# A change to a kernel

A Trainium2 kernel in raw Bass. Each change is traced through the code before it is run; then its result is given, and at the end why.

## The inputs

From the reference program:

~~~python
kernel_name = 'mk_cond_seq_d4_seqx_r8_e497c7'
~~~

The reference program's inputs, by name, type and shape:

~~~text
x: float32 [4, 256, 128]
cond_1024: float32 [4, 128]
mask_BxSxSx11_ik0: int32 [4, 256, 256, 11]
L0_cond_W_mod: float32 [128, 768]
L0_cond_b_mod: float32 [768]
L0_cond_W_qkv: float32 [128, 3072]
L0_cond_W_out: float32 [1024, 128]
L0_cond_b_out: float32 [128]
L0_cond_W1: float32 [128, 512]
L0_cond_b1: float32 [512]
L0_cond_W2: float32 [512, 128]
L0_cond_b2: float32 [128]
L1_cond_W_self: float32 [128, 256]
L1_cond_b_self: float32 [128]
L1_cond_w_bias: float32 [11]
L1_cond_b_bias: float32 []
L1_cond_Wq: float32 [2, 128, 128]
L1_cond_bq: float32 [2, 128]
L1_cond_Wk: float32 [2, 128, 128]
L1_cond_bk: float32 [2, 128]
L1_cond_Wout: float32 [2, 16, 8, 128]
L1_cond_bout: float32 [2, 128]
L2_cond_ln_g: float32 [128]
L2_cond_ln_b: float32 [128]
L2_cond_Wg: float32 [128, 128]
L2_cond_bg: float32 [128]
L2_cond_Wb: float32 [128, 128]
L2_cond_bb: float32 [128]
L2_cond_Wqkv: float32 [384, 128]
L2_cond_bqkv: float32 [384]
L2_cond_Wp: float32 [128, 128]
L2_cond_bp: float32 [128]
L2_cond_W1: float32 [512, 128]
L2_cond_b1: float32 [512]
L2_cond_W2: float32 [128, 512]
L2_cond_b2: float32 [128]
L3_cond_Wqkv: float32 [128, 384]
L3_cond_Wproj: float32 [128, 128]
L3_cond_bproj: float32 [128]
L3_cond_W1: float32 [128, 512]
L3_cond_b1: float32 [512]
L3_cond_W2: float32 [512, 128]
L3_cond_b2: float32 [128]
L3_cond_g1: float32 [128]
L3_cond_be1: float32 [128]
L3_cond_g2: float32 [128]
L3_cond_be2: float32 [128]
L3_cond_Wada: float32 [128, 768]
L3_cond_bada: float32 [768]
~~~

## The kernel

This version passes the check below. Parts that the changes do not touch are left out, as marked.

~~~python
import math
from contextlib import ExitStack
import concourse.bass as bass
from concourse import mybir
ALU = mybir.AluOpType
ACT = mybir.ActivationFunctionType
AX_X = mybir.AxisListType.X
F32 = mybir.dt.float32
BF16 = mybir.dt.bfloat16
I32 = mybir.dt.int32
B, T, D = 4, 256, 128
ROOMS = 2
H_ROOMS = 3
NT = T // 128
H = 16
DH0 = 64
DH = D // H
FF = 512
FC = FF // 128
NG, NL = 20, 11
NEG = -9000000000000000.0
MASKED = -1.0e30
EPS = 1e-5
# ... lines 24 to 27 left out
VEC_COLS = dict(mods=14, b_out0=1, b2_0=1, b1_0=4, b_self=1, bq1=2, bk1=2, bout1=2,
# ... lines 29 to 39 left out
VEC_AT, VEC_N = columns(VEC_COLS)
(SC0A, SH0A, G0A, GB0A, SC0B, SH0B, G0B, GB0B, SC2, SH2, G2, GB2,
 SC3A, SH3A, G3A, GB3A, SC3B, SH3B, G3B, GB3B) = range(20)
MODS = 20
GH = 4
GROUPS = H // GH
ST_LAG = GH + 2
PV_LAG = ST_LAG + 2
O_LAG = PV_LAG + 1
STEPS = H + O_LAG + 1
PT_RING = 3
EXP_LN_SET = "natural_log_exp_and_others"
GELU_SET = "gelu_and_others"
PARTS = 3
SLOTS = PARTS * PARTS
HEADS_PER_O = {0: 2, 2: 4, 3: 4}
EXP_SCALE = {0: float(DH0) ** -0.5, 2: 1.0, 3: float(DH) ** -0.5}
L1_UNITS = 2 * NT
L1_LAG = 5
ATTENTIONS = [(layer, b) for layer in (0, 2, 3) for b in range(B)]
HEAVY = [phase for layer, b in ATTENTIONS for phase in ([("gv", b)] if layer == 0 else []) + [("attention", layer, b)]]
def before(layer, b):
    return [("norm", "0a", b)] if layer == 0 else [("norm", f"{layer}a", b), ("qkv", layer, b)]
def after(layer, b):
    return {0: [("norm", "0b", b), ("mlp", 0, b), ("layer1", b)], 2: [("norm", "2b", b)],
            3: [("norm", "3b", b), ("mlp", 3, b)]}[layer]
LIGHT = before(0, 0) + before(0, 1) + [("edges", b) for b in range(B)]
for _n, _a in enumerate(ATTENTIONS):
    LIGHT += before(*ATTENTIONS[_n + ROOMS]) if _n + ROOMS < len(ATTENTIONS) else []
    LIGHT += [("project", *_a)] + after(*_a)
TICKS = dict(norm=6, edges=8, gv=H // 2 + NT + 1, attention=2 * STEPS, project=2, mlp=4, layer1=7 + L1_UNITS + L1_LAG + 1, qkv=5)
STACK_TICKS = 22
LIGHT_TICKS = 1
U_BASE = {a: H * n for n, a in enumerate(ATTENTIONS)}
G_BASE = {a: GROUPS * n for n, a in enumerate(ATTENTIONS)}
O_BASE = {a: sum(H // HEADS_PER_O[x[0]] for x in ATTENTIONS[:n]) for n, a in enumerate(ATTENTIONS)}
NORMS = [p for p in LIGHT if p[0] == "norm"]
NORMS_TO_H = [p for p in NORMS if p[1] != "2b"]
X_UPDATES = [p for p in LIGHT if p[0] in ("project", "mlp", "layer1") or p[:2] == ("norm", "2b")]
QKVS = [p for p in LIGHT if p[0] == "qkv"]
MLPS = [p for p in LIGHT if p[0] == "mlp"]
def x_before(phase):
    earlier = [p for p in LIGHT[:LIGHT.index(phase)] if p in X_UPDATES and p[-1] == phase[-1]]
    return X_UPDATES.index(earlier[-1]) + 1 if earlier else 0
def x_after(*phase):
    return X_UPDATES.index(phase) + 1
def h_after(name, b):
    return NORMS_TO_H.index(("norm", name, b)) + 1
def mT_step_of(group):
    return GH * (group + 1) + 1
SCORE_TICKS = 2 * mT_step_of(GROUPS - 1)
def schedule():
    order, ticks, ended = [], {}, {}
    step = 0
    def tick(phase):
        order.append(phase)
        ticks[phase] = ticks.get(phase, 0) + 1
        if ticks[phase] == TICKS[phase[0]]:
            ended[phase] = step
    def can_start(phase):
        name, *args = phase
        if name == "gv":
            return ("norm", "0a", *args) in ended
        if name == "attention":
            layer, b = args
            n = ATTENTIONS.index((layer, b))
            if n >= ROOMS and ("project", *ATTENTIONS[n - ROOMS]) not in ended:
                return False
            return ticks.get(("gv", b), 0) >= 2 if layer == 0 else ended.get(("qkv", layer, b), step) + STACK_TICKS <= step
        if name == "project":
            return ("attention", *args) in ended
        if name == "norm" and args[0] == "0a":
            return args[1] < H_ROOMS or ("attention", 0, args[1] - H_ROOMS) in ended
        if name == "qkv":
            return ticks.get(("attention", *ATTENTIONS[ATTENTIONS.index(tuple(args)) - ROOMS]), 0) > SCORE_TICKS
        return True
    while len(ended) < len(HEAVY) + len(LIGHT):
        last = None
        for phase in HEAVY:
            if phase not in ended and (phase in ticks or (can_start(phase) and (
                    last is None or last[0] == "gv" or ticks.get(last, 0) > SCORE_TICKS))):
                tick(phase)
            last = phase
        for _ in range(LIGHT_TICKS):
            phase = next((p for p in LIGHT if p not in ended), None)
            if phase and (phase in ticks or can_start(phase)):
                tick(phase)
        step += 1
    return order
def walk(phases):
    going = {}
    for phase in SCHEDULE:
        if phase not in going:
            name, *args = phase
            going[phase] = phases[name](*args) if name in phases else iter(())
        next(going[phase], None)
def mT_step(i):
    return next((g for g in range(GROUPS) if mT_step_of(g) == i), None)
SCHEDULE = schedule()
def s_plan():
    plan = []
    def gv(b):
        for n in range(H // 2):
            plan.append(("G", n, b))
            yield
        for t in range(NT):
            plan.extend([("V by act", t, b), ("V by dve", t, b)])
            yield
    def attention(*a):
        for i in range(STEPS):
            if i < H:
                plan.append(("s", U_BASE[a] + i))
            if mT_step(i) is not None:
                plan.append(("mT", G_BASE[a] + mT_step(i)))
            yield
            yield
    walk(dict(gv=gv, attention=attention))
    return plan
S_PLAN = s_plan()
S_BANK_OF = {key: n % 2 for n, key in enumerate(S_PLAN)}
# ... lines 160 to 162 left out
def work_plan():
    plan = []
    def norm(name, b):
        plan.append(("tok", name, b))
        for _ in range(4):
            yield
        plan.append(("fm", name, b))
        yield
    def project(layer, b):
        plan.append(("proj", layer, b))
        yield
    def mlp(layer, b):
        plan.extend(("ff", layer, c, b) for c in range(2))
        yield
        yield
        plan.append(("y", layer, b))
        yield
    def layer1(b):
        plan.append(("nz", b))
        yield
        yield
        plan.append(("sf", b))
        yield
        yield
        plan.extend([("q1", b), ("k1", b)])
        yield
        plan.append(("v1", b))
        yield
        yield
        for i in range(L1_UNITS + L1_LAG):
            if 0 <= i - 5 < L1_UNITS:
                plan.append(("y1", i - 5, b))
            if i < L1_UNITS:
                plan.append(("s1", i, b))
            if 0 <= i - 4 < L1_UNITS:
                plan.append(("wT", i - 4, b))
            yield
    def qkv(layer, b):
        plan.extend([("qk", layer, b), ("v", layer, b)])
        yield
    walk(dict(norm=norm, project=project, mlp=mlp, layer1=layer1, qkv=qkv))
    return {key: n for n, key in enumerate(plan)}
WORK = work_plan()
def cond_seq_kernel(nc, x_t, adj, w0, wqk0, w1, w2, w3, wp2, wproj3, vecs, rows, out_t):
    with ExitStack() as ctx:
        def sb(name, shape, dt=F32):
            return ctx.enter_context(nc.sbuf_tensor(name, shape, dt))
        def sem(name):
            return ctx.enter_context(nc.semaphore(name))
# ... lines 212 to 287 left out
        psum = ctx.enter_context(nc.psum_tensor("psum", [128, 8, 512], F32))
        S_BANK, ST_BANK, O_BANK, W_BANK = 0, 2, 4, 6
        scratch = nc.dram_tensor("scratch", [ROOMS, PARTS, 2, D, T], BF16).ap()
# ... lines 291 to 306 left out
            def _(sp):
                sp.dma_start(vec[:], vecs).then_inc(weights_in, 16)
                sp.dma_start(w0s[:], w0).then_inc(weights_in, 16)
                sp.dma_start(wqk0s, wqk0).then_inc(weights_in, 16)
                sp.dma_start(w1s[:], w1).then_inc(weights_in, 16)
                sp.dma_start(w2s[:], w2).then_inc(weights_in, 16)
                sp.dma_start(w3s[:], w3).then_inc(weights_in, 16)
                sp.dma_start(bv2[:], rows[0:1, 0:D].broadcast_to([128, D])).then_inc(weights_in, 16)
                sp.dma_start(wbias[:], rows[0:1, D:D + NL + 1].broadcast_to([128, NL + 1])).then_inc(weights_in, 16)
                sp.wait_ge(pads_zero, 2)
                for src, dst in ((wp2, wpad[2]), (wproj3, wpad[3])):
                    by_j = src.rearrange("(g j d) n -> j d g n", g=4, j=4)
                    for j in range(4):
                        sp.dma_start(dst[32 * j:32 * j + DH, :, :], by_j[j]).then_inc(weights_in, 16)
                sp.wait_ge(weights_in, 16 * 16)
# ... lines 322 to 364 left out
            def _(act):
                act.wait_ge(weights_in, 16 * 16)
                nc.scalar.activation(silu[:, 0, :], col(0, "cond", 0, B), ACT.Exp, scale=-1.0).then_inc(act_exp_c, 1)
                for n in range(4):
                    act.wait_ge(a0_full, n + 1)
                    nc.scalar.copy(a0[:, 4 * n:4 * n + 4, :], psum[:, n % 2, :]).then_inc(a0_free, 1)
            @block.vector
            def _(dve):
                done = [0]
                def step(ins):
                    done[0] += 1
                    ins.then_inc(setup_step, 1)
                    dve.wait_ge(setup_step, done[0])
                dve.wait_ge(weights_in, 16 * 16)
                dve.wait_ge(act_exp_c, 1)
                step(nc.vector.tensor_scalar(silu[:, 1, :], silu[:, 0, :], 1.0, None, ALU.add))
                step(nc.vector.reciprocal(silu[:, 2, :], silu[:, 1, :]))
                nc.vector.tensor_tensor(silu[:, 0, :], silu[:, 2, :], col(0, "cond", 0, B), ALU.mult).then_inc(silu_ready, 1)
                dve.wait_ge(mods_full, 1)
                bm = col(0, "mods", 0, 14)
                step(nc.vector.tensor_tensor(raw[:, :, :], psum[:, 2, 0:14 * B].rearrange("p (c b) -> p c b", b=B),
                                             bm.unsqueeze(2).broadcast_to([128, 14, B]), ALU.add))
                def mod(i):
                    return mods_all[:, i, :]
                def block_mods(base, sc, sh, gate, bias):
                    nc.vector.tensor_scalar(mod(base), raw[:, sc, :], 1.0, None, ALU.add)
                    nc.vector.tensor_copy(mod(base + 1), raw[:, sh, :])
                    nc.vector.tensor_copy(mod(base + 2), raw[:, gate, :])
                    step(nc.vector.tensor_scalar(mod(base + 3), raw[:, gate, :], bias, None, ALU.mult))
                block_mods(SC0A, 1, 0, 2, col(0, "b_out0"))
                block_mods(SC0B, 4, 3, 5, col(0, "b2_0"))
                block_mods(SC3A, 7, 6, 8, col(0, "bproj"))
                block_mods(SC3B, 10, 9, 11, col(0, "b2_3"))
                for sc, g, be in ((SC3A, "g1", "be1"), (SC3B, "g2", "be2")):
                    step(nc.vector.scalar_tensor_tensor(out=mod(sc + 1), in0=mod(sc), scalar=col(0, be), in1=mod(sc + 1),
                                                        op0=ALU.mult, op1=ALU.add))
                    step(nc.vector.tensor_scalar(mod(sc), mod(sc), col(0, g), None, ALU.mult))
                nc.vector.tensor_scalar(mod(SC2), raw[:, 12, :], col(0, "ln_g"), None, ALU.mult)
                nc.vector.scalar_tensor_tensor(out=mod(SH2), in0=raw[:, 12, :], scalar=col(0, "ln_b"), in1=raw[:, 13, :],
                                               op0=ALU.mult, op1=ALU.add)
                step(nc.vector.memset(mod(G2), 1.0))
                step(nc.vector.tensor_scalar(mod(GB2), mod(G2), col(0, "bp"), None, ALU.mult))
                nc.vector.tensor_scalar(bq1s[:], col(0, "bq1", 0, 2), float(DH) ** -0.5, None, ALU.mult)
                nc.vector.tensor_tensor(bout1[:], col(0, "bout1", 0), col(0, "bout1", 1), ALU.add)
                dve.wait_ge(qw_full, 1)
                nc.vector.tensor_copy(qw_all[:], psum[0:1, 3, 0:B * D]).then_inc(vcopy, 1)
                dve.wait_ge(vcopy, 1)
            @block.tensor
            def _(pe):
                pe.wait_ge(weights_in, 16 * 16)
                pe.wait_ge(silu_ready, 1)
                cond = col(0, "cond", 0, B)
                chunks = [(w0s, W0_AT["mod"][0] + D * c, silu[:, 0, :]) for c in range(6)]
                chunks += [(w3s, W3_AT["ada"][0] + D * c, silu[:, 0, :]) for c in range(6)]
                chunks += [(w2s, W2_AT["gamma"][0], cond), (w2s, W2_AT["beta"][0], cond)]
                for n, (w, at, c) in enumerate(chunks):
                    mm = nc.tensor.matmul(psum[:, 2, B * n:B * n + B], w[:, at:at + D], c, start=True, stop=True)
                mm.then_inc(mods_full, 1)
                wq = w1s[:, W1_AT["self_q"][0]:W1_AT["self_q"][1]]
                for b in range(B):
                    mm = nc.tensor.matmul(psum[0:1, 3, D * b:D * b + D], cond[:, b:b + 1], wq, start=True, stop=True)
                mm.then_inc(qw_full, 1)
                for n in range(4):
                    if n >= 2:
                        pe.wait_ge(a0_free, n - 1)
                    for h in range(4 * n, 4 * n + 4):
                        mm = nc.tensor.matmul(psum[:, n % 2, D * (h % 4):D * (h % 4) + D], wqk0s[:, 0, h, :],
                                              wqk0s[:, 1, h, :], start=True, stop=True)
                    mm.then_inc(a0_full, 1)
# ... lines 434 to 468 left out
        pairsum_ready = sem("pairsum_ready")
# ... lines 470 to 482 left out
        aff_biased = sem("aff_biased")
        amax_ready = sem("amax_ready")
        aff_shifted = sem("aff_shifted")
# ... lines 486 to 488 left out
        wgt_ready = sem("wgt_ready")
# ... lines 490 to 492 left out
        def slot(key):
            return WORK[key] % 2
        def bank(key):
            return psum[:, W_BANK + slot(key), :]
        def wait_full(eng, key):
            eng.wait_ge(work_full[slot(key)], WORK[key] // 2 + 1)
        read_by = {}
        in_order = list(WORK)
        def wait_free(pe, key):
            if WORK[key] >= 2:
                signal, value = read_by[in_order[WORK[key] - 2]]
                pe.wait_ge(signal, value)
        def s_bank(*key):
            return psum[:, S_BANK + S_BANK_OF[key], :]
# ... lines 507 to 515 left out
        with nc.Block() as block:
            @block.sync
            def _(sp):
                for b in range(B):
                    sp.dma_start(xT[:, b, :], x_t[b]).then_inc(x_loaded[b], 16)
                for b in range(B):
                    if b >= ROOMS:
                        sp.wait_ge(cond_step, 7 * (b - ROOMS) + 4)
                    for n in range(NT):
                        nodes = slice(n * 128, (n + 1) * 128)
                        sp.dma_start(adj_s[:, b % ROOMS, 0, n, :].rearrange("p (m l) -> p m l", l=NL),
                                     adj[b, nodes, 0:NG, :]).then_inc(adj_loaded[b], 16)
                        sp.dma_start(adj_s[:, b % ROOMS, 1, n, :].rearrange("p (m l) -> p m l", l=NL),
                                     adj[b, 0:NG, nodes, :].rearrange("m p l -> p m l")).then_inc(adj_loaded[b], 16)
                for a, (_, layer, b) in enumerate(QKVS):
                    r = b % ROOMS
                    if a >= ROOMS:
                        sp.wait_ge(stack_ready, 16 * 2 * SLOTS * (a - ROOMS + 1))
                    for p in range(PARTS):
                        sp.wait_ge((part1_ready, part2_ready, part3_ready)[p], (2, 1, 1)[p] * (a + 1))
                        sp.dma_start(scratch[r, p].rearrange("s f t -> f s t"), parts[:, r, p]
                                     ).then_inc(part_in_dram[p], 16)
                    sp.wait_ge(st_full, U_BASE[ATTENTIONS[B + a - ROOMS]] + H)
                    if a < ROOMS:
                        sp.wait_ge(stack_zero, 4 * (a + 1))
                    for p in range(PARTS):
                        sp.wait_ge(part_in_dram[p], 16 * (a + 1))
                        for s in range(2):
                            by_head = scratch[r, p, s].rearrange("(h d) t -> d h t", d=DH)
                            for o in range(PARTS):
                                n = PARTS * p + o if s == 0 else PARTS * o + p
                                sp.dma_start(stacks[DH * n:DH * n + DH, r, s], by_head).then_inc(stack_ready, 16)
                for b in range(B):
                    sp.wait_ge(x_ready, x_after("mlp", 3, b))
                    sp.dma_start(out_t[b], xT[:, b, :]).then_inc(out_stored, 16)
                sp.wait_ge(out_stored, 16 * B)
            @block.gpsimd
            def _(pool):
                sums, zeros, weights = [0], [0], [0]
                def attention(layer, b):
                    q0 = 128 if layer == 3 else 0
                    for i in range(STEPS):
                        yield
                        if 0 <= i - ST_LAG < H:
                            u = U_BASE[layer, b] + i - ST_LAG
                            pool.wait_ge(pt_ready, u + 1)
                            if u >= 2:
                                pool.wait_ge(pt_used, u - 1)
                            nc.gpsimd.tensor_tensor(pairsum[:, u % 2, q0:T], pt[:, u % PT_RING, q0:T],
                                                    pt[:, u % PT_RING, T:2 * T - q0], ALU.add
                                                    ).then_inc(pairsum_ready, 1)
                            sums[0] = u + 1
                        n = i - H - ST_LAG
                        if layer == 0 and b >= B - ROOMS and n >= 0:
                            pool.wait_ge(pairsum_ready, sums[0])
                            if weights[0]:
                                pool.wait_ge(wgt_ready, weights[0])
                            if n == 0:
                                pool.wait_ge(st_full, U_BASE[layer, b] + H)
                            nc.gpsimd.memset(big[64:128, b % ROOMS, n * H * T // 4:(n + 1) * H * T // 4], 0.0
                                             ).then_inc(stack_zero, 1)
                            zeros[0] += 1
                            pool.wait_ge(stack_zero, zeros[0])
                        yield
                def layer1(b):
                    first = L1_UNITS * b
                    for _ in range(7):
                        yield
                    for i in range(L1_UNITS + 4):
                        if i < L1_UNITS:
                            pool.wait_ge(aff_masked, first + i + 1)
                            if i == 0:
                                pool.wait_ge(cond_step, 7 * (b + 1))
                            t, d = i // 2, i % 2
                            bias = bias1[:, b, d, t * NG:(t + 1) * NG].unsqueeze(1).broadcast_to([128, H, NG])
                            nc.gpsimd.tensor_tensor(aff[:, i], aff[:, i], bias, ALU.add).then_inc(aff_biased, 1)
                        w = i - 1
                        if 0 <= w < L1_UNITS:
                            pool.wait_ge(amax_ready, first + w + 1)
                            pool.wait_ge(aff_biased, first + w + 1)
                            nc.gpsimd.tensor_tensor(aff[:, w], aff[:, w],
                                                    amax[:, w, :].unsqueeze(2).broadcast_to([128, H, NG]),
                                                    ALU.subtract).then_inc(aff_shifted, 1)
                        w = i - 3
                        if 0 <= w < L1_UNITS:
                            pool.wait_ge(arec_ready, first + w + 1)
                            if w >= 2:
                                wait_full(pool, ("wT", w - 2, b))
                            nc.gpsimd.tensor_tensor(wgt[:, w % 2, :, 0:NG], aff[:, w],
                                                    arec[:, w, :].unsqueeze(2).broadcast_to([128, H, NG]),
                                                    ALU.mult).then_inc(wgt_ready, 1)
                            weights[0] = first + w + 1
                        yield
                walk(dict(attention=attention, layer1=layer1))
            @block.scalar
            def _(act):
                def norm(name, b):
                    n = NORMS.index(("norm", name, b))
                    yield
                    yield
                    act.wait_ge(mv_ready, NT * (n + 1))
                    nc.scalar.activation(lnv[:], mv[:, :, 1], ACT.Ln, bias=eps[:, 0:1]
                                         ).then_inc(lnv_ready, 1)
                    act.wait_ge(lnv_ready, n + 1)
                    nc.scalar.activation(rstd[:], lnv[:], ACT.Exp, scale=-0.5).then_inc(rstd_ready, 1)
                def gv(b):
                    act.wait_ge(h_ready, h_after("0a", b))
                    nc.scalar.copy(hTb[:, b % H_ROOMS], hT0[:, b % H_ROOMS]).then_inc(hb_ready, 1)
                    for n in range(H // 2):
                        yield
                        act.wait_ge(g_ready, H // 2 * b + n + 1)
                        nc.scalar.copy(gTb[:, b % ROOMS, 2 * n:2 * n + 2], gT[:, b % ROOMS, 2 * n:2 * n + 2]
                                       ).then_inc(gb_ready, 1)
                    for t in range(NT):
                        if b >= ROOMS:
                            act.wait_ge(pt_used, U_BASE[0, b - ROOMS] + H)
                        act.wait_ge(v_full, 2 * (NT * b + t) + 1)
                        nc.scalar.copy(v0[:, b % ROOMS, t, 0:512], s_bank("V by act", t, b)).then_inc(v_by_act, 1)
                        yield
                def attention(layer, b):
                    width = NT * T if layer != 3 else T + 128
                    for i in range(STEPS):
                        g = mT_step(i)
                        if g is not None:
                            at = G_BASE[layer, b] + g
                            act.wait_ge(mT_full, at + 1)
                            nc.scalar.copy(mT[:, at % 2, :], s_bank("mT", at)[:, 0:T // 2].bitcast(BF16)
                                           ).then_inc(mT_ready, 1)
                        yield
                        if 0 <= i - ST_LAG < H:
                            u = U_BASE[layer, b] + i - ST_LAG
                            act.wait_ge(st_full, u + 1)
                            if u >= PT_RING:
                                act.wait_ge(pt_used, u - PT_RING + 1)
                            nc.scalar.activation(pt[:, u % PT_RING, 0:width], psum[:, ST_BANK + u % 2, 0:width],
                                                 ACT.Exp, scale=EXP_SCALE[layer]).then_inc(pt_ready, 1)
                        o = o_at(layer, i)
                        if o is not None:
                            o += O_BASE[layer, b]
                            act.wait_ge(pt_used, U_BASE[layer, b] + i - O_LAG + 1)
                            if o >= 2:
                                act.wait_ge(o_done, o - 1)
                            nc.scalar.activation(rden[:, o % 2, :], psum[:, O_BANK + o % 2, T:2 * T],
                                                 ACT.Ln).then_inc(lnsum_ready, 1)
                            act.wait_ge(lnsum_ready, o + 1)
                            nc.scalar.activation(rden[:, o % 2, :], rden[:, o % 2, :], ACT.Exp, scale=-1.0,
                                                 bias=(lnd if layer == 2 else zero)[:, 0:1]).then_inc(rden_ready, 1)
                        yield
                def mlp(layer, b):
                    yield
                    nc.scalar.preload_act_table_set(GELU_SET)
                    for c in range(FC):
                        key = ("ff", layer, c // 2, b)
                        wait_full(act, key)
                        done = FC * MLPS.index(("mlp", layer, b)) + c + 1
                        nc.scalar.activation(ff[:, c, :], bank(key)[:, (c % 2) * T:(c % 2 + 1) * T], ACT.Gelu,
                                             bias=col(0, "b1_0" if layer == 0 else "b1_3", c)
                                             ).then_inc(ff_ready, 1)
                        read_by[key] = (ff_ready, done)
                    nc.scalar.preload_act_table_set(EXP_LN_SET)
                def layer1(b):
                    first = L1_UNITS * b
                    for _ in range(3):
                        yield
                    wait_full(act, ("sf", b))
                    nc.scalar.activation(sfT[:], bank(("sf", b))[:, 0:T], ACT.Identity, bias=col(0, "b_self")
                                         ).then_inc(sf_ready, 1)
# ... lines 683 to 693 left out
                    for i in range(L1_UNITS + 4):
                        w = i - 2
                        if 0 <= w < L1_UNITS:
                            act.wait_ge(aff_shifted, first + w + 1)
                            nc.scalar.activation(aff[:, w], aff[:, w], ACT.Exp).then_inc(aff_exp, 1)
                        w = i - 4
                        if 0 <= w < L1_UNITS:
                            key = ("wT", w, b)
                            wait_full(act, key)
                            if w >= 2:
                                wait_full(act, ("y1", w - 2, b))
                            nc.scalar.copy(wT[:, w % 2, :], bank(key)).then_inc(wT_ready, 1)
                            read_by[key] = (wT_ready, first + w + 1)
                        yield
                def qkv(layer, b):
                    a = QKVS.index(("qkv", layer, b))
                    yield
                    act.wait_ge(s_full, U_BASE[ATTENTIONS[B + a - ROOMS]] + H)
                    if a >= ROOMS:
                        for p in range(PARTS):
                            act.wait_ge(part_in_dram[p], 16 * (a - ROOMS + 1))
                    key = ("qk", layer, b)
                    wait_full(act, key)
                    for s, name in enumerate("qk"):
                        nc.scalar.activation(parts[:, b % ROOMS, 0, s], bank(key)[:, s * T:(s + 1) * T], ACT.Identity,
# ... lines 719 to 721 left out
                    yield
                    act.wait_ge(rest_ready, 2 * (a + 1))
                    nc.scalar.copy(parts[:, b % ROOMS, 1], rest[:, b % ROOMS]).then_inc(part2_ready, 1)
                nc.scalar.preload_act_table_set(EXP_LN_SET)
                walk(dict(norm=norm, gv=gv, attention=attention, mlp=mlp, layer1=layer1, qkv=qkv))
            @block.vector
            def _(dve):
                xbs = [0]
                xb_at = [0] * B
                def residual(b, x_updates, gb):
                    if x_updates:
                        dve.wait_ge(x_ready, x_updates)
                    else:
                        dve.wait_ge(x_loaded[b], 16)
                    xbs[0] += 1
                    xb_at[b] = xbs[0]
                    nc.vector.tensor_scalar(xb[:, b], xT[:, b], mod(gb, b), None, ALU.add).then_inc(xb_ready, 1)
                def gated(key, b, gate, x_updates):
                    wait_full(dve, key)
                    dve.wait_ge(xb_ready, xb_at[b])
                    nc.vector.scalar_tensor_tensor(out=xT[:, b], in0=bank(key)[:, 0:T], scalar=mod(gate, b),
                                                   in1=xb[:, b], op0=ALU.mult, op1=ALU.add
                                                   ).then_inc(x_ready, 1)
                    read_by[key] = (x_ready, x_updates)
                def norm(name, b):
                    sc = {"0a": SC0A, "0b": SC0B, "2a": SC2, "2b": SC2, "3a": SC3A, "3b": SC3B}[name]
                    gb = {"0a": GB0A, "0b": GB0B, "2a": GB2, "2b": SH2, "3a": GB3A, "3b": GB3B}[name]
                    n = NORMS.index(("norm", name, b))
                    tok, fm = ("tok", name, b), ("fm", name, b)
                    yield
                    wait_full(dve, tok)
                    for t in range(NT):
                        nc.vector.bn_stats(stats[:, t, :], bank(tok)[:, t * 128:(t + 1) * 128]
                                           ).then_inc(stats_ready, 1)
                    for t in range(NT):
                        dve.wait_ge(stats_ready, NT * n + t + 1)
                        nc.vector.bn_aggr(mv[:, t, :], stats[:, t, :]).then_inc(mv_ready, 1)
                    yield
                    yield
                    dve.wait_ge(rstd_ready, n + 1)
                    dve.wait_ge(mv_ready, NT * (n + 1))
                    for t in range(NT):
                        nc.vector.tensor_scalar(xn[:, t, :], bank(tok)[:, t * 128:(t + 1) * 128],
                                                mv[:, t, 0:1], rstd[:, t:t + 1], ALU.subtract, ALU.mult
                                                ).then_inc(xn_ready, 1)
                    read_by[tok] = (xn_ready, NT * (n + 1))
                    residual(b, x_before(("norm", name, b)), gb)
                    yield
                    yield
                    wait_full(dve, fm)
                    if name == "2b":
                        dve.wait_ge(xb_ready, xb_at[b])
                        nc.vector.scalar_tensor_tensor(out=xT[:, b], in0=bank(fm)[:, 0:T], scalar=mod(sc, b),
                                                       in1=xb[:, b], op0=ALU.mult, op1=ALU.add
                                                       ).then_inc(x_ready, 1)
                        read_by[fm] = (x_ready, x_after("norm", "2b", b))
                    else:
                        if name == "0a" and b >= H_ROOMS:
                            dve.wait_ge(st_full, U_BASE[0, b - H_ROOMS] + H)
                        nc.vector.tensor_scalar(hT0[:, b % H_ROOMS] if name == "0a" else hL[:], bank(fm)[:, 0:T],
                                                mod(sc, b), mod(sc + 1, b),
                                                ALU.mult, ALU.add).then_inc(h_ready, 1)
                        read_by[fm] = (h_ready, h_after(name, b))
                    yield
                def gv(b):
# ... lines 787 to 791 left out
                            "p (h t) -> p h t", h=2)).then_inc(g_ready, 1)
                        yield
                    for t in range(NT):
                        if b >= ROOMS:
                            dve.wait_ge(pt_used, U_BASE[0, b - ROOMS] + H)
                        dve.wait_ge(v_full, 2 * (NT * b + t) + 2)
                        nc.vector.tensor_copy(v0[:, b % ROOMS, t, 512:1024], s_bank("V by dve", t, b)).then_inc(v_by_dve, 1)
                        yield
                def attention(layer, b):
                    for i in range(STEPS):
                        if i < H:
                            u = U_BASE[layer, b] + i
                            at = G_BASE[layer, b] + i // GH
                            g, j = at % 2, i % GH
                            bk = s_bank("s", u)
                            dve.wait_ge(s_full, u + 1)
                            if layer == 3:
                                nc.vector.tensor_reduce(negm[:, g, 0, j:j + 1], bk[:, 0:128], AX_X, ALU.max,
                                                        negate=True)
                                ins = nc.vector.tensor_reduce(negm[:, g, 1, j:j + 1], bk[:, 128:384], AX_X,
                                                              ALU.max, negate=True)
                            else:
                                ins = nc.vector.tensor_reduce(negm[:, g, :, j], bk.rearrange("p (q k) -> p q k", q=NT),
                                                              AX_X, ALU.max, negate=True)
                            ins.then_inc(max_done, 1)
                            if j == GH - 1:
                                dve.wait_ge(max_done, u + 1)
                                if at >= 2:
                                    dve.wait_ge(mT_full, at - 1)
                                hi, lo = m2[:, g, :, 0:GH], m2[:, g, :, GH:2 * GH]
                                nc.vector.tensor_copy(hi, negm[:, g]).then_inc(negm_hi, 1)
                                dve.wait_ge(negm_hi, at + 1)
                                nc.vector.tensor_tensor(lo, negm[:, g], hi, ALU.subtract).then_inc(m2_ready, 1)
                        yield
                        o = o_at(layer, i)
                        if o is not None:
                            c = o
                            o += O_BASE[layer, b]
                            dve.wait_ge(rden_ready, o + 1)
                            nc.vector.tensor_tensor(oT[:, b % ROOMS, c, :], psum[:, O_BANK + o % 2, 0:T],
                                                    rden[:, o % 2, :], ALU.mult).then_inc(o_done, 1)
                        yield
                def project(layer, b):
                    yield
                    gated(("proj", layer, b), b, {0: G0A, 2: G2, 3: G3A}[layer], x_after("project", layer, b))
                def mlp(layer, b):
                    for _ in range(3):
                        yield
                    gated(("y", layer, b), b, {0: G0B, 3: G3B}[layer], x_after("mlp", layer, b))
                def edges(b):
                    adj_m = [adj_s[:, b % ROOMS, d].rearrange("p i (m l) -> p (i m) l", l=NL) for d in range(2)]
                    wb = wbias[:, 0:NL].unsqueeze(1).broadcast_to([128, NT * NG, NL])
# ... lines 844 to 855 left out
                    dve.wait_ge(cond_step, 7 * b + 4)
                    nc.vector.tensor_scalar(keep1[:, b], cond1[:], 0.0, None, ALU.is_gt).then_inc(cond_step, 1)
                    dve.wait_ge(cond_step, 7 * b + 5)
                    nc.vector.tensor_scalar(cond1[:], keep1[:, b], 1.0, -NEG, ALU.subtract, ALU.mult
# ... lines 860 to 864 left out
                    yield
                def layer1(b):
                    first = L1_UNITS * b
                    yield
# ... lines 869 to 898 left out
                    for i in range(L1_UNITS + L1_LAG):
# ... lines 900 to 927 left out
                        yield
                    dve.wait_ge(y1_sum, first + L1_UNITS)
                    nc.vector.scalar_tensor_tensor(out=xT[:, b], in0=sfb[:], scalar=0.0, in1=xT[:, b],
                                                   op0=ALU.max, op1=ALU.add).then_inc(x_ready, 1)
                def qkv(layer, b):
                    a = QKVS.index(("qkv", layer, b))
                    qk, v = ("qk", layer, b), ("v", layer, b)
# ... lines 935 to 959 left out
                    nc.vector.tensor_tensor(parts[:, b % ROOMS, 2], rest[:, b % ROOMS], parts[:, b % ROOMS, 1], ALU.subtract
                                            ).then_inc(part3_ready, 1)
                walk(dict(norm=norm, gv=gv, attention=attention, project=project, mlp=mlp, edges=edges,
                          layer1=layer1, qkv=qkv))
            @block.tensor
            def _(pe):
                def done(ins, key):
                    ins.then_inc(work_full[slot(key)], 1)
                def norm(name, b):
                    n = NORMS.index(("norm", name, b))
                    if x_before(("norm", name, b)):
                        pe.wait_ge(x_ready, x_before(("norm", name, b)))
                    else:
                        pe.wait_ge(x_loaded[b], 16)
                    key = ("tok", name, b)
                    wait_free(pe, key)
                    for t in range(NT):
                        ins = nc.tensor.transpose(bank(key)[:, t * 128:(t + 1) * 128], xT[:, b, t * 128:(t + 1) * 128],
                                                  ident[:])
                    done(ins, key)
                    for _ in range(4):
                        yield
                    key = ("fm", name, b)
                    wait_free(pe, key)
                    pe.wait_ge(xn_ready, NT * (n + 1))
                    for t in range(NT):
                        ins = nc.tensor.transpose(bank(key)[:, t * 128:(t + 1) * 128], xn[:, t, :], ident[:])
                    done(ins, key)
                    yield
                def gv(b):
# ... lines 990 to 997 left out
                    for t in range(NT):
                        for n, key in enumerate((("V by act", t, b), ("V by dve", t, b))):
                            wait_s_bank_free(pe, *key)
                            at = W0_AT["v"][0] + 512 * n
                            nc.tensor.matmul(s_bank(*key), hT0[:, b % H_ROOMS, t * 128:(t + 1) * 128],
                                             w0s[:, at:at + 512], start=True, stop=True).then_inc(v_full, 1)
                        yield
                def attention(layer, b):
                    hpo = HEADS_PER_O[layer]
                    if layer != 0:
# ... lines 1008 to 1062 left out
                    def values(h):
# ... lines 1064 to 1083 left out
                        if q0:
                            nc.tensor.matmul(bk[at:at + m, T:T + q0], ones[:, 0:m], weights[:, 0:q0],
                                             start=True, stop=True)
                        pe.wait_ge(pairsum_ready, u + 1)
                        ins = nc.tensor.matmul(bk[at:at + m, T + q0:2 * T], ones[:, 0:m], pairsum[:, u % 2, q0:T],
                                               start=True, stop=True)
# ... lines 1090 to 1092 left out
                    for i in range(STEPS):
                        if i < H:
                            scores(i)
                        if mT_step(i) is not None:
                            shift_rows(mT_step(i))
                        yield
                        if 0 <= i - ST_LAG < H:
                            scores_t(i - ST_LAG)
                        if 0 <= i - PV_LAG < H:
                            values(i - PV_LAG)
                        yield
                def project(layer, b):
                    chunks = H // HEADS_PER_O[layer]
                    key = ("proj", layer, b)
# ... lines 1107 to 1115 left out
                def mlp(layer, b):
                    ws, at = (w0s, W0_AT) if layer == 0 else (w3s, W3_AT)
                    pe.wait_ge(h_ready, h_after("0b" if layer == 0 else "3b", b))
                    for n in range(2):
                        key = ("ff", layer, n, b)
                        wait_free(pe, key)
                        for c in range(2):
                            w = at["w1"][0] + (2 * n + c) * 128
                            ins = nc.tensor.matmul(bank(key)[:, c * T:(c + 1) * T], ws[:, w:w + 128], hL[:],
                                                   start=True, stop=True)
                        done(ins, key)
                    yield
                    yield
                    key = ("y", layer, b)
                    wait_free(pe, key)
                    for c in range(FC):
                        pe.wait_ge(ff_ready, FC * MLPS.index(("mlp", layer, b)) + c + 1)
                        ins = nc.tensor.matmul(bank(key)[:, 0:T], ws[:, at["w2"][0] + c * 128:at["w2"][0] + (c + 1) * 128],
                                               ff[:, c, :], start=(c == 0), stop=(c == FC - 1))
                    done(ins, key)
                    yield
                def layer1(b):
                    first = L1_UNITS * b
                    def w1(name, d=0):
                        at = W1_AT[name][0] + d * D
                        return w1s[:, at:at + D]
                    pe.wait_ge(x_ready, x_after("mlp", 0, b))
                    wait_free(pe, ("nz", b))
                    done(nc.tensor.matmul(bank(("nz", b))[0:1, 0:T], ones[:, 0:1], xT[:, b], start=True, stop=True),
# ... lines 1145 to 1227 left out
def kernel(**inputs):
# ... lines 1229 to 1232 left out
    def pack(*blocks):
        return np.ascontiguousarray(np.concatenate(blocks, axis=1))
# ... lines 1235 to 1237 left out
    def vcols(*vectors):
        return [v.reshape(-1, 128).T for v in vectors]
# ... lines 1240 to 1267 left out
    args = {}
    for name, v in arrays.items():
        arrays[name] = v = np.ascontiguousarray(v)
        args[name] = nc.dram_tensor(name, v.shape, mybir.dt.from_np(v.dtype), kind="ExternalInput").ap()
    out_t = nc.dram_tensor("out_t", (B, D, T), F32, kind="ExternalOutput").ap()
# ... lines 1273 to 1276 left out
~~~

## The check

Each version is built for the chip and then run in the instruction-level simulator with its race detector on. The run must end, and the outputs must be finite and agree with the reference within bounds. A version can fail by a data race, a semaphore race, a deadlock, NaN or inf, wrong values, a read of memory that it has not written, or a refusal by the build. The simulator fills memory that was never written with NaN and refuses most reads of bytes that still belong to an earlier tile.

## Change 1, to the kernel above

~~~diff
--- before.py
+++ after.py
@@ -41,6 +41,7 @@
 (SC0A, SH0A, G0A, GB0A, SC0B, SH0B, G0B, GB0B, SC2, SH2, G2, GB2,
  SC3A, SH3A, G3A, GB3A, SC3B, SH3B, G3B, GB3B) = range(20)
 MODS = 20
+POOLF = ACTF = DVEF = True
 GH = 4
 GROUPS = H // GH
 ST_LAG = GH + 2
@@ -67,8 +68,10 @@
 for _n, _a in enumerate(ATTENTIONS):
     LIGHT += before(*ATTENTIONS[_n + ROOMS]) if _n + ROOMS < len(ATTENTIONS) else []
     LIGHT += [("project", *_a)] + after(*_a)
-TICKS = dict(norm=6, edges=8, gv=H // 2 + NT + 1, attention=2 * STEPS, project=2, mlp=4, layer1=7 + L1_UNITS + L1_LAG + 1, qkv=5)
-STACK_TICKS = 22
+FM_TICK = 5
+Y_TICK = 3
+TICKS = dict(norm=FM_TICK + 2, edges=8, gv=H // 2 + 2 * NT + 1, attention=2 * STEPS, project=2, mlp=Y_TICK + 2, layer1=7 + L1_UNITS + L1_LAG + 1, qkv=5)
+STACK_TICKS = 18
 LIGHT_TICKS = 1
 U_BASE = {a: H * n for n, a in enumerate(ATTENTIONS)}
 G_BASE = {a: GROUPS * n for n, a in enumerate(ATTENTIONS)}
@@ -92,7 +95,7 @@
     order, ticks, ended = [], {}, {}
     step = 0
     def tick(phase):
-        order.append(phase)
+        order[-1][phase in LIGHT].append(phase)
         ticks[phase] = ticks.get(phase, 0) + 1
         if ticks[phase] == TICKS[phase[0]]:
             ended[phase] = step
@@ -114,6 +117,7 @@
             return ticks.get(("attention", *ATTENTIONS[ATTENTIONS.index(tuple(args)) - ROOMS]), 0) > SCORE_TICKS
         return True
     while len(ended) < len(HEAVY) + len(LIGHT):
+        order.append(([], []))
         last = None
         for phase in HEAVY:
             if phase not in ended and (phase in ticks or (can_start(phase) and (
@@ -126,13 +130,14 @@
                 tick(phase)
         step += 1
     return order
-def walk(phases):
+def walk(phases, light_first=False):
     going = {}
-    for phase in SCHEDULE:
-        if phase not in going:
-            name, *args = phase
-            going[phase] = phases[name](*args) if name in phases else iter(())
-        next(going[phase], None)
+    for heavy, light in SCHEDULE:
+        for phase in light + heavy if light_first else heavy + light:
+            if phase not in going:
+                name, *args = phase
+                going[phase] = phases[name](*args) if name in phases else iter(())
+            next(going[phase], None)
 def mT_step(i):
     return next((g for g in range(GROUPS) if mT_step_of(g) == i), None)
 SCHEDULE = schedule()
@@ -143,8 +148,9 @@
             plan.append(("G", n, b))
             yield
         for t in range(NT):
-            plan.extend([("V by act", t, b), ("V by dve", t, b)])
-            yield
+            for name in ("V by act", "V by dve"):
+                plan.append((name, t, b))
+                yield
     def attention(*a):
         for i in range(STEPS):
             if i < H:
@@ -164,7 +170,7 @@
     plan = []
     def norm(name, b):
         plan.append(("tok", name, b))
-        for _ in range(4):
+        for _ in range(FM_TICK):
             yield
         plan.append(("fm", name, b))
         yield
@@ -173,8 +179,8 @@
         yield
     def mlp(layer, b):
         plan.extend(("ff", layer, c, b) for c in range(2))
-        yield
-        yield
+        for _ in range(Y_TICK):
+            yield
         plan.append(("y", layer, b))
         yield
     def layer1(b):
@@ -606,7 +612,7 @@
                                                     ALU.mult).then_inc(wgt_ready, 1)
                             weights[0] = first + w + 1
                         yield
-                walk(dict(attention=attention, layer1=layer1))
+                walk(dict(attention=attention, layer1=layer1), light_first=POOLF)
             @block.scalar
             def _(act):
                 def norm(name, b):
@@ -631,6 +637,7 @@
                             act.wait_ge(pt_used, U_BASE[0, b - ROOMS] + H)
                         act.wait_ge(v_full, 2 * (NT * b + t) + 1)
                         nc.scalar.copy(v0[:, b % ROOMS, t, 0:512], s_bank("V by act", t, b)).then_inc(v_by_act, 1)
+                        yield
                         yield
                 def attention(layer, b):
                     width = NT * T if layer != 3 else T + 128
@@ -723,7 +730,7 @@
                     act.wait_ge(rest_ready, 2 * (a + 1))
                     nc.scalar.copy(parts[:, b % ROOMS, 1], rest[:, b % ROOMS]).then_inc(part2_ready, 1)
                 nc.scalar.preload_act_table_set(EXP_LN_SET)
-                walk(dict(norm=norm, gv=gv, attention=attention, mlp=mlp, layer1=layer1, qkv=qkv))
+                walk(dict(norm=norm, gv=gv, attention=attention, mlp=mlp, layer1=layer1, qkv=qkv), light_first=ACTF)
             @block.vector
             def _(dve):
                 xbs = [0]
@@ -766,8 +773,8 @@
                                                 ).then_inc(xn_ready, 1)
                     read_by[tok] = (xn_ready, NT * (n + 1))
                     residual(b, x_before(("norm", name, b)), gb)
-                    yield
-                    yield
+                    for _ in range(FM_TICK - 2):
+                        yield
                     wait_full(dve, fm)
                     if name == "2b":
                         dve.wait_ge(xb_ready, xb_at[b])
@@ -792,6 +799,7 @@
                             "p (h t) -> p h t", h=2)).then_inc(g_ready, 1)
                         yield
                     for t in range(NT):
+                        yield
                         if b >= ROOMS:
                             dve.wait_ge(pt_used, U_BASE[0, b - ROOMS] + H)
                         dve.wait_ge(v_full, 2 * (NT * b + t) + 2)
@@ -835,7 +843,7 @@
                     yield
                     gated(("proj", layer, b), b, {0: G0A, 2: G2, 3: G3A}[layer], x_after("project", layer, b))
                 def mlp(layer, b):
-                    for _ in range(3):
+                    for _ in range(Y_TICK + 1):
                         yield
                     gated(("y", layer, b), b, {0: G0B, 3: G3B}[layer], x_after("mlp", layer, b))
                 def edges(b):
@@ -960,7 +968,7 @@
                     nc.vector.tensor_tensor(parts[:, b % ROOMS, 2], rest[:, b % ROOMS], parts[:, b % ROOMS, 1], ALU.subtract
                                             ).then_inc(part3_ready, 1)
                 walk(dict(norm=norm, gv=gv, attention=attention, project=project, mlp=mlp, edges=edges,
-                          layer1=layer1, qkv=qkv))
+                          layer1=layer1, qkv=qkv), light_first=DVEF)
             @block.tensor
             def _(pe):
                 def done(ins, key):
@@ -977,7 +985,7 @@
                         ins = nc.tensor.transpose(bank(key)[:, t * 128:(t + 1) * 128], xT[:, b, t * 128:(t + 1) * 128],
                                                   ident[:])
                     done(ins, key)
-                    for _ in range(4):
+                    for _ in range(FM_TICK):
                         yield
                     key = ("fm", name, b)
                     wait_free(pe, key)
@@ -1001,7 +1009,7 @@
                             at = W0_AT["v"][0] + 512 * n
                             nc.tensor.matmul(s_bank(*key), hT0[:, b % H_ROOMS, t * 128:(t + 1) * 128],
                                              w0s[:, at:at + 512], start=True, stop=True).then_inc(v_full, 1)
-                        yield
+                            yield
                 def attention(layer, b):
                     hpo = HEADS_PER_O[layer]
                     if layer != 0:
@@ -1124,8 +1132,8 @@
                             ins = nc.tensor.matmul(bank(key)[:, c * T:(c + 1) * T], ws[:, w:w + 128], hL[:],
                                                    start=True, stop=True)
                         done(ins, key)
-                    yield
-                    yield
+                    for _ in range(Y_TICK):
+                        yield
                     key = ("y", layer, b)
                     wait_free(pe, key)
                     for c in range(FC):
~~~

### Trace

1. Hunks in order.
- `POOLF = ACTF = DVEF = True`: new flags.
- `FM_TICK = 5`, `Y_TICK = 3`: norm has 7 ticks, mlp 5, gv 8 + 4 + 1 = 13; `STACK_TICKS` goes from 22 to 18.
- `schedule()` emits a (heavy, light) pair of lists per step; `walk` may run light before heavy.
- `s_plan`: the two V keys of one t take separate ticks (S banks 0 and 1).
- `work_plan`: fm at tick 5, y at tick 3 (W banks).
- Pool, ACT and DVE walk with `light_first`; PE's walk is not in the diff.
- ACT gv: one more yield per t. DVE gv: a yield before each V copy. DVE norm and mlp: waits moved. PE: yields matched to the plans.

2. Norm, mlp and gv alignment. PE fm is at tick 5; DVE does stats at 1, xn at 3, then `FM_TICK - 2` = 3 yields, so fm is read at tick 6. PE y is at tick 3, and DVE `gated` follows 4 yields, at tick 4. ACT copies "V by act" at gv ticks 8 and 10, the ticks of PE's matmuls. The tick counts fit.

3. `read_by` is filled while ACT and DVE are traced, before PE's block. Each entry carries an absolute count (`xn_ready, NT * (n + 1)`), so changing the walk order does not alter its value. `xb_at` and `weights[0]` also keep their meaning. No stale wait value results here.

4. The central question: PE issues heavy then light in each step, while DVE now issues light then heavy. A cycle needs a step s where DVE light waits for PE light of s, and PE heavy waits for DVE heavy of s. The steps must be numbered.
- Light: norm 0a 0 in steps 0–6, norm 0a 1 in 7–13, four edges phases in 14–45, norm 0a 2 in 46–52. Project (0,0) waits for attention (0,0) to end.
- Heavy: `STEPS` = 16 + 9 + 1 = 26, so attention has 52 ticks. gv 0 starts at step 7 (norm ended at 6). Attention (0,0) starts at 8, when gv has two ticks, and ends at 59.
- `SCORE_TICKS` = 2 * 17 = 34. gv 1 starts when attention (0,0) has 35 ticks: step 42. Attention (0,1) starts at 43, has 35 ticks at 77, so gv 2 starts at 77 and attention (0,2) at 78. Project (0,0) must have ended for that.
- Light continues: project 59–60, norm 0b 0 in 61–67, mlp 68–72, layer1(0) with 7 + 4 + 5 + 1 = 17 ticks in 73–89.
The project gate is therefore met at step 60.

5. How many S-bank keys fall in one step? Attention tick 0 coincides with gv tick 1. At attention tick 10, i = 5, the plan adds ("s", 5) and, since `mT_step_of(0)` = 4 + 1 = 5, ("mT", 0). That is gv tick 11, which after the split adds ("V by dve", 1, b). With heavy order gv then attention, the three keys are consecutive: k, k+1, k+2. By `n % 2`, mT shares its bank with V by dve of the same step. PE's mT write must follow the reader of that V: `nc.vector.tensor_copy(v0[...512:1024], s_bank("V by dve", t, b)).then_inc(v_by_dve, 1)`. `wait_s_bank_free` and `shift_rows` are left out, but two banks leave no other legal order: the V data must be copied before mT overwrites it.

6. Where does DVE issue that copy? Its G loop has eight g_ready increments (ACT waits for `H // 2 * b + n + 1`) with a yield each, so the V part begins no earlier than tick 8. The added yield puts t=0 at tick 9 and t=1 at tick 11. For gv 2 this is step 77 + 11 = 88, in the heavy half. So PE heavy of step 88 waits for DVE heavy of step 88.

7. What is in the light half of the four such steps? Step 18: edges(0), which has no PE key in `WORK`. Step 53: nothing, since project cannot start before 59. Those two close: DVE light does not wait for PE. Step 88: layer1(0), tick 88 − 73 = 15.

8. Tick 15 of layer1 on PE: the plan has nz at 0, sf at 2, q1/k1 at 4, v1 at 5, and the loop from 7. Tick 15 is i = 8, where `0 <= i - 5 < L1_UNITS` gives ("y1", 3, 0). That matmul is PE light of step 88, issued after PE heavy of 88. PE's own layer1 lines are partly left out; the matching of ticks rests on `WORK`, whose order the two work_full counters require.

9. Does DVE wait for y1(3) before its heavy half of 88? ACT's printed loop reads only wT, and Pool cannot access PSUM, as the Trainium skill's page on PSUM states, so DVE is the reader left for y1. Its loop has `range(L1_UNITS + L1_LAG)` = 9 trips with a yield each, followed by `dve.wait_ge(y1_sum, first + L1_UNITS)` and the x_ready write. That tail must fall within ticks 0–16, or it never runs; thus the loop starts by tick 7 and ends by tick 15. The y1(3) read lies in lines 900–927, which are left out, but being inside the loop it is issued at tick 15 at the latest, in the light half. It must wait for PE's y1(3).

10. Step 88 assembled:
- DVE: light (wait for y1(3) full) comes before heavy (copy V by dve, t=1, b=2).
- PE: heavy (V matmul, scores(5), mT(0), which needs that copy) comes before light (y1(3) matmul).
DVE waits for PE's y1(3), PE waits for DVE's V copy. The Trainium skill's VectorE queue is strict FIFO and PE's matmuls start in program order, so neither queue can pass its blocked head. The previous version ran heavy first on DVE, so the copy preceded the y1 wait; `light_first=DVEF` removes that.

11. Could another reader break the cycle? mT's bank is held by V by dve only, and ACT's half v0[0:512] uses the other key. No other engine copies those columns. The cycle stays.

12. Remaining places. scores(0) at attention tick 0 probably needs gb of the same step from ACT heavy (`scores` left out); at steps 8, 43, 78 and 113 the light is norm tick 1, edges, layer1 tick 5 and layer1 tick 2. ACT's printed same-tick wait, wT at i = 4..7, falls on ticks 11–14, so none of those meets it. `STACK_TICKS` = 18 only moves attention's start; `stack_ready` waits guard data (lines left out). gv 3's triple is at step 123, layer1(1) tick 12, with a similar same-tick risk, but later.

13. Weighing: the cycle at step 88 depends on fixed program order, not timing, and precedes any output. Hidden lines could alter it only if DVE read y1 elsewhere, which the tick count excludes. The forecast is a deadlock in the simulator.

Verdict before the run: it deadlocks (chance of passing: 14 in 100).

### Result

The version deadlocked.

~~~text
DeadlockException: Deadlock detected!
simulate(): machine quiescent with 6 timeline(s) still parked — deadlock:
  Core 0: PE waits for DVE, DVE waits for PE.
  Core 0: PE is stuck at I-5166 (EventSemaphore, just before kernel.py:1044): v_by_dve (Sem137) is 5 and must be >= 6. DVE I-3051 (TensorCopy, kernel.py:806) would add 1, but comes 4 instructions after I-3045, where DVE is stuck; 2 more instructions would add to it.
  Core 0: DVE is stuck at I-3045 (EventSemaphore, just before kernel.py:916): work_full0 (Sem112) is 14 and must be >= 15. PE I-5174 (Matmult, kernel.py:1195) would add 1, but comes 7 instructions after I-5166, where PE is stuck; 69 more instructions would add to it.
  Core 0: SP is stuck at I-268 (DMACopy, kernel.py:542): part1_ready (Sem139) is 0 and must be >= 2. ACT I-1740 (Activation, kernel.py:725) would add 1, but comes 117 instructions after I-1545, where ACT is stuck; 15 more instructions would add to it.
  Core 0: PL is stuck at I-636 (EventSemaphore, just before kernel.py:570): pt_ready (Sem155) is 32 and must be >= 33. ACT I-1548 (Activation, kernel.py:657) would add 1, but comes 2 instructions after I-1545, where ACT is stuck; 159 more instructions would add to it.
  Core 0: ACT is stuck at I-1545 (TensorCopy, kernel.py:649): mT_full (Sem152) is 8 and must be >= 9. PE I-5168 (Matmult, kernel.py:1044) would add 1, but comes 2 instructions after I-5166, where PE is stuck; 39 more instructions would add to it.
~~~

## Trying a fix

Step 10 found it: `v_by_dve` 5 against 6 is PE's wait, `work_full0` 14 against 15 is DVE's, likely y1(3). A repair must keep S-bank keys to two per step; starting attention one gv tick later does so, keeping the V split and `light_first`.

~~~diff
--- before.py
+++ after.py
@@ -109,5 +109,5 @@
             if n >= ROOMS and ("project", *ATTENTIONS[n - ROOMS]) not in ended:
                 return False
-            return ticks.get(("gv", b), 0) >= 2 if layer == 0 else ended.get(("qkv", layer, b), step) + STACK_TICKS <= step
+            return ticks.get(("gv", b), 0) >= 3 if layer == 0 else ended.get(("qkv", layer, b), step) + STACK_TICKS <= step
         if name == "project":
             return ("attention", *args) in ended
~~~

Attention tick 0 now meets gv tick 2, so V by dve of t=1 falls on attention tick 9, which has no key, and s 5 with mT 0 on gv tick 12. With two keys per step, each bank's previous reader likely belongs to an earlier step. Later phases shift against each other, and layers 2 and 3 have not yet run under `light_first`; left-out waits there are the main risk. Chance of passing: 77 in 100.

The patched version failed with a data race.

~~~text
RaceCondition: Serialization hazard (Pool instruction with Q7 core 4 writing SBUF partitions 64-79 then Pool instruction with Q7 core 0 writing SBUF partitions 64-79): the earlier instruction is Pool instruction #125 and engine Pool is only synchronized with Pool instructions through #124 when the current instruction issues; two Q7 cores both reading, or both writing, the same 16 SBUF partitions at the same time can corrupt data and hang the Pool engine (seen on trn2 hardware). Make the Pool engine wait for the earlier instruction's completion before it issues the current one.
Earlier instruction:
I-781 :  PL TensorTensor wait:S[cond_step]>=21 out=[dt.float32@room4_set:[[1280, 128], [1, 320]]] in=[dt.float32@room4_set:[[1280, 128], [1, 320]], dt.float32@bias1_set+160:[[320, 128], [0, 16], [1, 20]]] op=AluOpType.add  update:S[aff_biased]++1
Current instruction:
[cut]
~~~

### A second try, on top of the first

The first cycle is gone; a fault that it hid now shows. The earlier instruction, I-781 (#125), waits for `cond_step` 21 = 7 * 3, so it is the bias add of `layer1(2)` at i = 0. The current instruction is cut off; the writer of partitions 64-79 on core 0 is likely the `big[64:128, ...]` memset. By the tick counts, attention (0,3) starts at step 117, so n = 0 falls at 117 + 45 = 162; `layer1(2)` starts at 155, so i = 0 falls at 155 + 7 = 162. `light_first=POOLF` issues the add first. The memset waits for `pairsum_ready` and `wgt_ready`, not `aff_biased`. The subtraction before later memsets has the same gap through `aff_shifted`. The fix awaits both counts; the order of queues alone separates no cores.

~~~diff
--- before.py
+++ after.py
@@ -558,5 +558,5 @@
             @block.gpsimd
             def _(pool):
-                sums, zeros, weights = [0], [0], [0]
+                sums, zeros, weights, biased, shifted = [0], [0], [0], [0], [0]
                 def attention(layer, b):
                     q0 = 128 if layer == 3 else 0
@@ -577,4 +577,8 @@
                             if weights[0]:
                                 pool.wait_ge(wgt_ready, weights[0])
+                            if biased[0]:
+                                pool.wait_ge(aff_biased, biased[0])
+                            if shifted[0]:
+                                pool.wait_ge(aff_shifted, shifted[0])
                             if n == 0:
                                 pool.wait_ge(st_full, U_BASE[layer, b] + H)
@@ -596,4 +600,5 @@
                             bias = bias1[:, b, d, t * NG:(t + 1) * NG].unsqueeze(1).broadcast_to([128, H, NG])
                             nc.gpsimd.tensor_tensor(aff[:, i], aff[:, i], bias, ALU.add).then_inc(aff_biased, 1)
+                            biased[0] = first + i + 1
                         w = i - 1
                         if 0 <= w < L1_UNITS:
@@ -603,4 +608,5 @@
                                                     amax[:, w, :].unsqueeze(2).broadcast_to([128, H, NG]),
                                                     ALU.subtract).then_inc(aff_shifted, 1)
+                            shifted[0] = first + w + 1
                         w = i - 3
                         if 0 <= w < L1_UNITS:
~~~

Before each memset Pool now waits for every pair sum, bias add, subtraction and weight product it has issued, and the `stack_zero` wait already covers what follows. The counts belong to instructions already in Pool's queue, so these waits close no cycle. Layers 2 and 3 remain unproven under `light_first`, and left-out waits may hide another same-step dependency there. Chance of passing: 78 in 100.

The patched version passed the check.

The pass confirms that both faults are gone; the patched version was not run on a chip. It cures them and gives up one gv tick of head start. No run tested the `aff_shifted` wait alone.

"A repair must keep S-bank keys to two" is too strong: DVE walking heavy first also breaks that cycle. Of the "later memsets", only step 164 has the gap. The message bears out y1(3), which is key 28 of `WORK`, so slot 0 and count 15. The memset is the only instruction of the printed Pool block that starts at partition 64.

## Why change 1 failed

The first rule is in-order issue against semaphore waits. VectorE is strict FIFO and matmuls keep program order, so a chip would hang too (not run). Before the change DVE walked heavy first, and both V keys of t=1 fell in gv tick 9, before mT(0).

The second rule is from the Trainium skill's GPSIMD page: consecutive Pool instructions are no barrier between Q7 cores. A memset that starts at partition 64 puts other cores on partitions that the full-width operations also write.

Each core takes its own share in order, so waiting for the newest Pool instruction covers the older ones. Before the change, the memsets of attention (0,3) met `layer1(2)` from i = 5 on, where that newest one was a weight product. The change moved them to its start. Walking heavy first on Pool alone would leave the subtraction uncovered at step 164.

The trace in hindsight. Steps 5 to 10 decide the first fault, and the message confirms the cycle. Step 9 says "ACT's printed loop reads only wT": that holds for PSUM banks alone, since the same loop also reads `aff`. The cycle needs both `light_first=DVEF`, which step 10 names, and the split of the V ticks, which step 5 names.

Steps 5 and 9 rested on the left-out `wait_s_bank_free`, `shift_rows` and `layer1`; the message bears out both waits. Step 12's later case at step 123 was never reached; in the patched version mT no longer shares a step with that V key.

No step of the trace looked at the memset beside the Pool work of `layer1`, where the second fault lay. Step 3 checked only that `weights[0]` keeps its meaning, not that its wait still covers the newest Pool instruction.

To carry over. When one engine's issue order within a schedule step is reversed and another's is not, list for each step the waits of all engines and look for a cycle. Check above all a step where a bank is written twice. On Pool, before an instruction that puts other cores on the same partitions, check also that a wait covers the newest earlier instruction that uses them.
